# A change to a kernel

A Trainium2 kernel in Tile. Each change is traced through the code before it is run; then its result is given, and at the end why.

## The kernel

This version passes the check below. Parts that the changes do not touch are left out, as marked.

~~~python
from contextlib import ExitStack
import concourse.bass as bass
import concourse.tile as tile
from concourse import mybir
from concourse.masks import make_identity
from concourse._compat import with_exitstack
F32 = mybir.dt.float32
F32R = mybir.dt.float32r
AF = mybir.ActivationFunctionType
ALU = mybir.AluOpType
AX = mybir.AxisListType
PSUM = bass.MemoryType.PSUM
DRAM = bass.MemoryType.DRAM
N = 512
D = 256
NW = 4
EPS = 1e-5
HID = 682
@with_exitstack
def tile_decoder(
    ctx: ExitStack,
    tc: tile.TileContext,
# ... lines 23 to 28 left out
):
    nc = tc.nc
    B = x.shape[0]
    const = ctx.enter_context(tc.tile_pool(name="const", bufs=1))
    ident = const.tile([128, 128], F32, name="ident")
    make_identity(nc, ident)
    nhalf = const.tile([128, 16], F32, name="nhalf")
    nc.vector.memset(nhalf, -0.5)
    drp = ctx.enter_context(tc.tile_pool(name="drp", bufs=2, space=DRAM))
    dr1 = ctx.enter_context(tc.tile_pool(name="dr1", bufs=1, space=DRAM))
    NL = f_w1.shape[0]
    xd = [[dr1.tile([N, D], F32, name=f"xd{s}_{b}") for b in range(B)] for s in range(2 * NL + 2)]
    def tok(a):
        return a.rearrange("(w p) d -> p w d", p=128)
    def mm(out_, a, b_, start, stop):
        nc.tensor.matmul(out_, a, b_, start=start, stop=stop)
    def mm3(out_, terms):
        n = len(terms)
        for i, (a, b_) in enumerate(terms):
            mm(out_, a, b_, i == 0, i == n - 1)
    def passes(ah, al, bh, bl):
        return [(ah, bh), (ah, bl), (al, bh)]
    def load_split(wp, stg, name, src, cols):
        h = wp.tile([128, 2, cols], F32R, name=name + "h", tag=name + "h")
        l = wp.tile([128, 2, cols], F32R, name=name + "l", tag=name + "l")
        v = src.rearrange("(c p) m -> p c m", p=128)
        for c in range(2):
            f = stg.tile([128, cols], F32, name="wst", tag="wst")
            nc.sync.dma_start(out=f, in_=v[:, c])
            nc.scalar.copy(h[:, c], f)
            nc.vector.tensor_tensor(l[:, c], f, h[:, c].bitcast(F32), ALU.subtract)
        return h, l
    def transpose_split(psp, tag, src, hi, lo):
        ps = psp.tile([128, 512], F32, name="trp", tag=tag)
        for w in range(NW):
            nc.tensor.transpose(ps[:, w * 128:(w + 1) * 128], src[:, w, :], ident)
        nc.scalar.copy(hi, ps)
        nc.vector.tensor_tensor(lo, ps, hi.bitcast(F32), ALU.subtract)
    def layer_norm(sp, y, o):
        st = sp.tile([128, NW, 6], F32, name="lnst", tag="lnst")
        mv = sp.tile([128, NW, 2], F32, name="lnmv", tag="lnmv")
        for w in range(NW):
            nc.vector.bn_stats(st[:, w], y[:, w])
            nc.vector.bn_aggr(mv[:, w], st[:, w])
        rstd_scale(sp, mv, y, o)
    def rstd_of(sp, mv):
        rs = sp.tile([128, NW], F32, name="lnrs", tag="lnrs")
        nc.gpsimd.tensor_scalar(rs, mv[:, :, 1], EPS, None, ALU.add)
        nc.gpsimd.tensor_tensor(rs, rs, nhalf[:, :NW], ALU.pow)
        return rs
    def rstd_scale(sp, mv, y, o):
        rs = rstd_of(sp, mv)
        for w in range(NW):
            nc.vector.tensor_scalar(
                o[:, w], y[:, w], mv[:, w, 0:1], rs[:, w:w + 1], ALU.subtract, ALU.mult
            )
    def attentions():
        with ExitStack() as es:
            wp = es.enter_context(tc.tile_pool(name="aw", bufs=1))
            stk = es.enter_context(tc.tile_pool(name="stk", bufs=1))
            stg = es.enter_context(tc.tile_pool(name="awst", bufs=1))
            p2 = es.enter_context(tc.tile_pool(name="ap2", bufs=2))
            p1 = es.enter_context(tc.tile_pool(name="ap1", bufs=1))
            ptp = es.enter_context(tc.tile_pool(name="ptp", bufs=8))
            sp = es.enter_context(tc.tile_pool(name="asm", bufs=3))
            ps_s = es.enter_context(tc.tile_pool(name="ps_s", bufs=2, space=PSUM))
            ps_t = es.enter_context(tc.tile_pool(name="ps_t", bufs=3, space=PSUM))
            ps_o = es.enter_context(tc.tile_pool(name="ps_o", bufs=1, space=PSUM))
            ps_m = es.enter_context(tc.tile_pool(name="ps_m", bufs=2, space=PSUM))
            cs = wp.tile([128, 2, N], F32, name="cs")
            nc.sync.dma_start(out=cs, in_=t_cs.rearrange("t p n -> p t n"))
            NST = 3
            ones = wp.tile([2, N], F32, name="ones")
            nc.vector.memset(ones, 1.0)
            Qst, Kst = [], []
            for i in range(NST):
                q = stk.tile([128, 4, N], F32R, name=f"Qst{i}")
                k = stk.tile([128, 4, N], F32R, name=f"Kst{i}")
# ... lines 107 to 116 left out
            for i in range(2):
                v = stk.tile([128, NW, 16, 32], F32, name=f"Vst{i}")
                nc.gpsimd.memset(v, 1.0)
                Vst.append(v)
            state = {"nst": 0, "nv": 0}
            def load_weights(kind):
                W = {}
                if kind == 0:
                    W["qk"] = load_split(wp, stg, "wqk", s_wqk, 512)
                    W["v"] = load_split(wp, stg, "wv", s_wv, 256)
                    W["p"] = load_split(wp, stg, "wp", s_wp, 256)
                else:
                    h = wp.tile([128, 2, 512], F32R, name="wqkh", tag="wqkh")
                    l = wp.tile([128, 2, 512], F32R, name="wqkl", tag="wqkl")
                    for j, src in enumerate((c_wq, c_wk)):
                        v = src.rearrange("(c p) m -> p c m", p=128)
                        f = stg.tile([128, 2, 256], F32, name="wst2", tag="wst")
                        nc.sync.dma_start(out=f, in_=v)
                        hh = h[:, :, j * 256:(j + 1) * 256]
                        nc.scalar.copy(hh, f)
                        nc.vector.tensor_tensor(
                            l[:, :, j * 256:(j + 1) * 256], f, hh.bitcast(F32), ALU.subtract
                        )
                    W["qk"] = (h, l)
                    W["v"] = load_split(wp, stg, "wv", c_wv, 256)
                    W["p"] = load_split(wp, stg, "wp", c_wo, 256)
                    bqk = wp.tile([128, 4], F32, name="bqk")
                    nc.sync.dma_start(out=bqk, in_=c_bqk)
                    W["bqk"] = bqk
                    bv = wp.tile([128, D], F32, name="bv")
                    nc.sync.dma_start(out=bv, in_=c_bv.to_broadcast([128, D]))
                    W["bv"] = bv
                    bo = wp.tile([128, D], F32, name="bo")
                    nc.sync.dma_start(out=bo, in_=c_bo.to_broadcast([128, D]))
                    W["bo"] = bo
                return W
            def from_dram_T(src, name):
                f = p1.tile([128, 2, N], F32, name="xTf", tag="xTf")
                nc.sync.dma_start(out=f, in_=src.rearrange("(c p) n -> p c n", p=128))
                h = p1.tile([128, 2, N], F32R, name=name + "h", tag=name + "h")
                l = p1.tile([128, 2, N], F32R, name=name + "l", tag=name + "l")
                nc.scalar.copy(h, f)
                nc.gpsimd.tensor_tensor(l, f, h.bitcast(F32), ALU.subtract)
                return h, l
            def proj_stage(kind, b, W):
                S = {}
                if kind == 0:
                    xh, xl = from_dram_T(xT[b], "xq")
                    kh, kl = xh, xl
                    xr = p2.tile([128, NW, D], F32, name="xr", tag="xr")
                    nc.sync.dma_start(out=xr, in_=tok(x[b]))
                    S["res"] = xr
                else:
                    kh, kl = from_dram_T(ctxT[b], "xk")
                    xh = p1.tile([128, 2, N], F32R, name="xqh", tag="xqh")
                    xl = p1.tile([128, 2, N], F32R, name="xql", tag="xql")
                    xr = p2.tile([128, NW, D], F32, name="xr", tag="xr")
                    nc.sync.dma_start(out=xr, in_=tok(xd[0][b]))
                    for c in range(2):
                        transpose_split(
                            ps_m, "m", xr[:, :, c * 128:(c + 1) * 128], xh[:, c], xl[:, c]
                        )
                    nc.gpsimd.tensor_tensor(
                        xr, xr, W["bo"].unsqueeze(1).to_broadcast([128, NW, D]), ALU.add
                    )
                    S["res"] = xr
                wh, wl = W["qk"]
                dh = []
                for j in range(2):
                    sh, sl = (xh, xl) if j == 0 else (kh, kl)
                    hi = p2.tile([128, 2, N], F32R, name="phi", tag="phi")
                    lo = p2.tile([128, 2, N], F32R, name="plo", tag="plo")
                    if kind == 0:
                        A = p1.tile([128, 2, N], F32, name="A", tag="A")
                        T2 = p1.tile([128, 2, N], F32, name="T2", tag="T2")
                    for e in range(2):
                        ps = ps_m.tile([128, N], F32, name="pqk", tag="m")
# ... lines 194 to 200 left out
                        else:
                            bb = W["bqk"][:, j * 2 + e:j * 2 + e + 1]
                            nc.scalar.activation(hi[:, e], ps, AF.Identity, bias=bb)
                            nc.vector.scalar_tensor_tensor(
                                lo[:, e], ps, bb, hi[:, e].bitcast(F32), ALU.add, ALU.subtract
                            )
                    if kind == 0:
# ... lines 208 to 215 left out
                        nc.scalar.copy(hi, A)
                        nc.vector.tensor_tensor(lo, A, hi.bitcast(F32), ALU.subtract)
                    d = drp.tile([16, 2, 8, 2, N], F32, name=f"dh{j}", tag=f"dh{j}")
# ... lines 219 to 223 left out
                    dh.append(d)
                S["stk"] = []
                S["dh"] = dh
                V = Vst[state["nv"] % 2]
                state["nv"] += 1
                vh, vl = W["v"]
                for w in range(NW):
                    ps = ps_m.tile([128, D], F32, name="pv", tag="m")
# ... lines 232 to 244 left out
                S["V"] = V
                S["OT"] = [None, None]
                return S
            def fill_stage(S, half):
                dh = S["dh"]
                if True:
                    i = state["nst"] % NST
                    state["nst"] += 1
                    Q, K = Qst[i], Kst[i]
                    for j, T in enumerate((Q, K)):
                        v = dh[j].rearrange(
                            "(hf g two) r i e n -> hf two (r i e) g n", hf=2, two=2
                        )[half]
                        for par in range(2):
                            r0 = par * 64
                            both, one = (r0 + 16, r0) if j == 0 else (r0, r0 + 32)
                            nc.sync.dma_start(
                                out=T[both:both + 32].bitcast(F32), in_=v[par, 0:32]
                            )
                            nc.sync.dma_start(
                                out=T[one:one + 16].bitcast(F32), in_=v[par, 0:16]
                            )
                    S["stk"].append((Q, K))
            def max_stage(S, half):
                Q, K = S["stk"][half]
                nm = sp.tile([128, NW, 8], F32, name="nm", tag="nm")
                for h8 in range(8):
                    g, par = divmod(h8, 2)
                    r = slice(par * 64, par * 64 + 62)
                    for qc in range(NW):
                        ps = ps_s.tile([128, N], F32, name="pss", tag="s")
                        mm(ps, Q[r, g, qc * 128:qc * 128 + 128], K[r, g, :], True, True)
                        nc.vector.tensor_reduce(
                            nm[:, qc, h8:h8 + 1], ps, AX.X, ALU.max, negate=True
                        )
                pm = ps_m.tile([8, N], F32, name="pm", tag="m")
                for qc in range(NW):
                    nc.tensor.transpose(pm[:, qc * 128:qc * 128 + 128], nm[:, qc, :], ident)
                mh = sp.tile([8, N], F32R, name="mh", tag="mh")
                ml = sp.tile([8, N], F32R, name="ml", tag="ml")
                nc.scalar.copy(mh, pm)
                nc.vector.tensor_tensor(ml, pm, mh.bitcast(F32), ALU.subtract)
                md = drp.tile([2, 8, N], F32, name="md", tag="md")
                nc.sync.dma_start(out=md[0], in_=mh.bitcast(F32))
                nc.sync.dma_start(out=md[1], in_=ml.bitcast(F32))
                for par in range(2):
                    nc.sync.dma_start(
                        out=Q[par * 64 + 62:par * 64 + 64].bitcast(F32),
                        in_=md.rearrange("r (g two) n -> two r g n", two=2)[par],
                    )
            def pv_stage(S, half, scale):
                Q, K = S["stk"][half]
                V = S["V"]
                od = drp.tile([2, 128, N], F32, name="od", tag="od")
                for gi in range(2):
                    po = ps_o.tile([128, N], F32, name="po", tag="o")
                    for kc in range(NW):
                        pts = []
                        for hh in range(4):
                            g, par = gi * 2 + hh // 2, hh % 2
                            r = slice(par * 64, par * 64 + 64)
                            ps = ps_t.tile([128, N], F32, name="pst", tag="t")
                            mm(ps, K[r, g, kc * 128:kc * 128 + 128], Q[r, g, :], True, True)
                            pt = ptp.tile([128, N], F32, name="pt", tag="pt")
                            nc.scalar.activation(pt, ps, AF.Exp, scale=scale)
                            pts.append(pt)
                        for hh in range(4):
                            head = half * 8 + gi * 4 + hh
                            mm(
                                po[hh * 32:hh * 32 + 32, :], V[:, kc, head, :], pts[hh],
                                kc == 0, kc == NW - 1,
                            )
                    ob = p2.tile([128, N], F32, name="ob", tag="ob")
                    nc.scalar.copy(ob, po)
                    nc.sync.dma_start(out=od[gi], in_=ob)
                odv = od.rearrange("g (h r) n -> (g h) r n", r=32)
                sm = sp.tile([128, 32], F32, name="sm", tag="sm")
                nc.sync.dma_start(
                    out=sm, in_=odv[:, 16].rearrange("h (j n) -> h j n", n=32)
                )
                OTr = p2.tile([128, N], F32, name="OTr", tag="OTr")
                nc.sync.dma_start(out=OTr, in_=odv[:, 0:16])
                rs = sp.tile([128, 32], F32, name="rs", tag="rs")
                nc.vector.reciprocal(rs, sm)
                rd = drp.tile([8, N], F32, name="rd", tag="rd")
                nc.sync.dma_start(out=rd.rearrange("h (j n) -> (h j) n", n=32), in_=rs)
                R = p2.tile([128, N], F32, name="R", tag="R")
                nc.sync.dma_start(
                    out=R, in_=rd.unsqueeze(1).to_broadcast([8, 16, N])
                )
                nc.gpsimd.tensor_tensor(OTr, OTr, R, ALU.mult)
                OTh = p2.tile([128, N], F32R, name="OTh", tag=f"OTh{half}")
                OTl = p2.tile([128, N], F32R, name="OTl", tag=f"OTl{half}")
                nc.scalar.copy(OTh, OTr)
                nc.vector.tensor_tensor(OTl, OTr, OTh.bitcast(F32), ALU.subtract)
                S["OT"][half] = (OTh, OTl)
            def end_stage(S, b, W):
                wh, wl = W["p"]
                y = S["res"]
                for w in range(NW):
                    ps = ps_m.tile([128, D], F32, name="pp", tag="m")
                    ts = slice(w * 128, w * 128 + 128)
                    t = []
                    for half in range(2):
                        oh, ol = S["OT"][half]
                        t += passes(oh[:, ts], ol[:, ts], wh[:, half], wl[:, half])
                    mm3(ps, t)
                    nc.vector.tensor_tensor(y[:, w], ps, S["res"][:, w], ALU.add)
                layer_norm(sp, y, y)
                nc.sync.dma_start(out=tok(xd[kind][b]), in_=y)
# ... lines 355 to 358 left out
            Ws = {0: load_weights(0)}
            St = {}
            def begin(i):
                kind, b = seq[i]
                if kind not in Ws:
                    Ws[kind] = load_weights(kind)
                St[i] = proj_stage(kind, b, Ws[kind])
            begin(0)
            fill_stage(St[0], 0)
            max_stage(St[0], 0)
            fill_stage(St[0], 1)
            max_stage(St[0], 1)
            for i in range(len(seq)):
                kind, b = seq[i]
                sc = 0.25 if kind == 0 else 1.0
                nxt = i + 1 < len(seq)
                late = nxt and seq[i + 1] == (1, 0) and B == 1
                if nxt and not late:
                    begin(i + 1)
                    fill_stage(St[i + 1], 0)
                pv_stage(St[i], 0, sc)
                if nxt and not late:
                    max_stage(St[i + 1], 0)
                    fill_stage(St[i + 1], 1)
                pv_stage(St[i], 1, sc)
                end_stage(St[i], b, Ws[kind])
                if late:
                    begin(i + 1)
                    fill_stage(St[i + 1], 0)
                    max_stage(St[i + 1], 0)
                    fill_stage(St[i + 1], 1)
                if nxt:
                    max_stage(St[i + 1], 1)
                del St[i]
    attentions()
    def local_attention(l):
        with ExitStack() as es:
            wp = es.enter_context(tc.tile_pool(name="lw", bufs=1))
            stg = es.enter_context(tc.tile_pool(name="lwst", bufs=2))
            p2 = es.enter_context(tc.tile_pool(name="lp2", bufs=2))
            p3 = es.enter_context(tc.tile_pool(name="lp3", bufs=3))
            sp = es.enter_context(tc.tile_pool(name="lsm", bufs=4))
            ps_m = es.enter_context(tc.tile_pool(name="lps_m", bufs=3, space=PSUM))
            ps_s = es.enter_context(tc.tile_pool(name="lps_s", bufs=2, space=PSUM))
            ps_t = es.enter_context(tc.tile_pool(name="lps_t", bufs=2, space=PSUM))
            ps_o = es.enter_context(tc.tile_pool(name="lps_o", bufs=1, space=PSUM))
            wqh, wql = load_split(wp, stg, "fwqkv", f_wqkv[l], 1536)
            woh = wp.tile([128, 4, D], F32R, name="fwoh")
            wol = wp.tile([128, 4, D], F32R, name="fwol")
            f = stg.tile([128, 4, D], F32, name="wst3", tag="wst")
# ... lines 409 to 411 left out
            mask = wp.tile([128, 2, 256], F32, name="mask")
            nc.sync.dma_start(out=mask, in_=t_mask.rearrange("t p n -> p t n"))
            xp = wp.tile([128, 4, NW, 64], F32, name="xp")
            nc.sync.dma_start(out=xp, in_=t_xp.rearrange("t (w p) d -> p t w d", p=128))
            qk = wp.tile([128, 4, 64], F32, name="qk")
# ... lines 417 to 428 left out
            for b in range(B):
                xs = p2.tile([128, NW, D], F32, name="xs", tag="xs")
                nc.sync.dma_start(out=xs, in_=tok(xd[1 + 2 * l][b]))
                x0h = p2.tile([128, N], F32R, name="x0h", tag="x0h")
                x0l = p2.tile([128, N], F32R, name="x0l", tag="x0l")
                x1h = p2.tile([128, N + 1], F32R, name="x1h", tag="x1h")
                x1l = p2.tile([128, N + 1], F32R, name="x1l", tag="x1l")
# ... lines 436 to 439 left out
                kTh = p2.tile([128, 4, N], F32R, name="kTh", tag="kTh")
                kTl = p2.tile([128, 4, N], F32R, name="kTl", tag="kTl")
                V = p2.tile([128, NW, N], F32, name="V", tag="V")
                for w in range(NW):
                    ts = slice(w * 128, w * 128 + 128)
                    qTh = p3.tile([128, 4, 128], F32R, name="qTh", tag="qTh")
                    qTl = p3.tile([128, 4, 128], F32R, name="qTl", tag="qTl")
                    for j in range(3):
                        ps = ps_m.tile([128, N], F32, name="pqkv", tag="m")
# ... lines 449 to 455 left out
                        sq = p2.tile([128, N], F32, name="sq", tag="sq")
                        nc.scalar.activation(sq, ps, AF.Square)
                        ss = sp.tile([128, 8], F32, name="ss", tag="ss")
# ... lines 459 to 462 left out
                        rn = sp.tile([128, 8], F32, name="rn", tag="rn")
                        nc.gpsimd.tensor_tensor(rn, ss, nhalf[:, :8], ALU.pow)
                        qn = p2.tile([128, 8, 64], F32, name="qn", tag="qn")
# ... lines 466 to 469 left out
                        T2 = p2.tile([128, 8, 64], F32, name="rT2", tag="rT2")
# ... lines 471 to 479 left out
                        T1 = p2.tile([128, 8, 64], F32, name="rT1", tag="rT1")
# ... lines 481 to 484 left out
                        pt = ps_t.tile([128, 4, 128], F32, name="ptr", tag="t")
# ... lines 486 to 496 left out
                    P = p2.tile([128, 8, 256], F32, name="P", tag="P")
                    sm = sp.tile([128, 8], F32, name="lsum", tag="lsum")
                    for h0 in (0, 1, 4, 5):
                        r = slice(h0 % 2 * 64, h0 % 2 * 64 + 64)
                        heads = (h0, h0 + 2)
                        ps = ps_s.tile([128, 2, 256], F32, name="pls", tag="s")
# ... lines 503 to 506 left out
                        ms = p3.tile([128, 2, 256], F32, name="ms", tag="ms")
                        n8 = sp.tile([128, 2], F32, name="n8", tag="n8")
# ... lines 509 to 520 left out
                    rs = sp.tile([128, 8], F32, name="lrs", tag="lrs")
# ... lines 522 to 527 left out
                    PT = p2.tile([128, 8, 2, 128], F32, name="PT", tag="PT")
                    for g in range(4):
                        pt = ps_t.tile([128, 2, 2, 128], F32, name="ptp", tag="t")
# ... lines 531 to 537 left out
                    po = ps_o.tile([128, 4, 128], F32, name="plo", tag="o")
# ... lines 539 to 547 left out
                    OTh = p2.tile([128, 4, 128], F32R, name="LOTh", tag="LOTh")
                    OTl = p2.tile([128, 4, 128], F32R, name="LOTl", tag="LOTl")
                    nc.scalar.copy(OTh, po)
                    nc.vector.tensor_tensor(OTl, po, OTh.bitcast(F32), ALU.subtract)
                    py = ps_m.tile([128, D], F32, name="py", tag="m")
# ... lines 553 to 558 left out
    def feed_forward(l):
        last = l == f_w1.shape[0] - 1
        with ExitStack() as es:
            wp = es.enter_context(tc.tile_pool(name="mw", bufs=1))
            stg = es.enter_context(tc.tile_pool(name="mwst", bufs=1))
            p2 = es.enter_context(tc.tile_pool(name="mp2", bufs=2))
            up = es.enter_context(tc.tile_pool(name="mup", bufs=2))
            sp = es.enter_context(tc.tile_pool(name="msm", bufs=4))
            ps_m = es.enter_context(tc.tile_pool(name="mps_m", bufs=2, space=PSUM))
            ps_g = es.enter_context(tc.tile_pool(name="mps_g", bufs=4, space=PSUM))
            ps_o = es.enter_context(tc.tile_pool(name="mps_o", bufs=2, space=PSUM))
            NC1 = 11 * 128
            w1h = wp.tile([128, 2, NC1], F32R, name="w1h")
            w1l = wp.tile([128, 2, NC1], F32R, name="w1l")
            w1f = stg.tile([128, 2, NC1], F32, name="w1f")
            gb = wp.tile([128, 2, 2], F32, name="gb")
            nc.sync.dma_start(out=gb[:, 0], in_=f_g[l].rearrange("(c p) -> p c", p=128))
            nc.sync.dma_start(out=gb[:, 1], in_=f_b[l].rearrange("(c p) -> p c", p=128))
            b1 = wp.tile([128, 11], F32, name="b1")
# ... lines 578 to 588 left out
            b2 = wp.tile([128, D], F32, name="b2")
# ... lines 590 to 597 left out
            pb = ps_m.tile([128, 11], F32, name="pb", tag="m")
# ... lines 599 to 604 left out
            b1e = wp.tile([128, 11], F32, name="b1e")
# ... lines 606 to 610 left out
            w2h = wp.tile([128, 6, D], F32R, name="w2h")
            w2l = wp.tile([128, 6, D], F32R, name="w2l")
            w2f = stg.tile([128, 6, D], F32, name="w2f")
# ... lines 614 to 622 left out
            for b in range(B):
                hs = p2.tile([128, NW, 128], F32, name="hs", tag="hs")
                nc.vector.memset(hs[0:1, 0], 0.0)
                src = xd[2 + 2 * l][b]
                xs = p2.tile([128, NW, D], F32, name="xs", tag="xs")
# ... lines 628 to 633 left out
                hn = p2.tile([128, 2, NW, 128], F32, name="hn", tag="hn")
                st = sp.tile([128, NW, 2, 6], F32, name="hst", tag="hst")
                mv = sp.tile([128, NW, 2], F32, name="hmv", tag="hmv")
# ... lines 637 to 647 left out
                hTh = p2.tile([128, 2, N], F32R, name="hTh", tag="hTh")
                hTl = p2.tile([128, 2, N], F32R, name="hTl", tag="hTl")
                for c in range(2):
                    transpose_split(ps_m, "m", hn[:, c], hTh[:, c], hTl[:, c])
                xb = p2.tile([128, NW, D], F32, name="xb", tag="xb")
# ... lines 653 to 655 left out
                U = []
                def w1_terms(j, m):
                    t = []
                    for c in range(2):
                        s = slice(j * 128, j * 128 + m)
                        t += passes(w1h[:, c, s], w1l[:, c, s], hTh[:, c], hTl[:, c])
                    return t
                for c in range(6):
                    rows = 128 if c < 5 else 42
                    if c < 5:
                        pa = ps_g.tile([128, N], F32, name="pa", tag="g")
                        mm3(pa, w1_terms(c, 128))
                        pg = ps_g.tile([128, N], F32, name="pg", tag="g")
                        mm3(pg, w1_terms(5 + c, 128))
                        gin, gbias, abias = pg, b1e[:, 5 + c:6 + c], b1e[:, c:c + 1]
                    else:
                        pa = ps_g.tile([128, N], F32, name="pat", tag="g")
# ... lines 673 to 675 left out
                    gg = p2.tile([128, N], F32, name="gg", tag="gg")
# ... lines 677 to 680 left out
                    uh = up.tile([128, N], F32R, name="uh", tag=f"uh{c}")
                    ul = up.tile([128, N], F32R, name="ul", tag=f"ul{c}")
# ... lines 683 to 687 left out
                if last:
                    x0 = p2.tile([128, NW, D], F32, name="x0", tag="x0")
                    nc.sync.dma_start(out=x0, in_=tok(xd[1][b]))
                    nc.gpsimd.tensor_tensor(xb, xb, x0, ALU.add)
                for w in range(NW):
                    ts = slice(w * 128, w * 128 + 128)
                    po = ps_o.tile([128, D], F32, name="po2", tag="o")
# ... lines 695 to 707 left out
def layout(inputs):
# ... lines 709 to 735 left out
    fr = np.tile(fr, (16, 1)).astype(np.float64)
    a["t_cs"] = np.stack([np.cos(fr), np.sin(fr)]).astype(np.float32)
    half = np.arange(0, 64, 2, dtype=np.float32)
# ... lines 739 to 741 left out
    sc = base[None, :] ** ((t - N // 2) / 64.0)[:, None].astype(np.float64)
# ... lines 743 to 753 left out
_ARGS = ["x", "xT", "ctxT", "s_wqk", "s_wv", "s_wp", "c_wq", "c_wk", "c_wv", "c_wo", "c_bqk",
         "c_bv", "c_bo", "f_wqkv", "f_qs", "f_ks", "f_wo", "f_g", "f_b", "f_w1", "f_b1", "f_w2",
         "f_b2", "t_cs", "t_xp", "t_mask"]
def kernel(**inputs):
# ... lines 758 to 762 left out
    for n in _ARGS:
        a = arrays[n]
        args.append(nc.dram_tensor(n, a.shape, mybir.dt.from_np(a.dtype), kind="ExternalInput").ap())
    o = nc.dram_tensor("out", arrays["x"].shape, F32, kind="ExternalOutput").ap()
# ... lines 767 to 771 left out
~~~

## The check

Each version is built for the chip and then run in the instruction-level simulator with its race detector on. The run must end, and the outputs must be finite and agree with the reference within bounds. A version can fail by a data race, a semaphore race, a deadlock, NaN or inf, wrong values, a read of memory that it has not written, or a refusal by the build. The simulator fills memory that was never written with NaN and refuses most reads of bytes that still belong to an earlier tile. Tile gives a tile its slot at its first write; tiles of one tag take their slots in the order in which the code first writes them, while other ready work may be reordered; a deadlock over slots is found when the kernel is built.

## Change 1, to the kernel above

~~~diff
--- before.py
+++ after.py
@@ -77,11 +77,23 @@
         nc.gpsimd.tensor_tensor(rs, rs, nhalf[:, :NW], ALU.pow)
         return rs
     def rstd_scale(sp, mv, y, o):
-        rs = rstd_of(sp, mv)
+        rstd_apply(rstd_of(sp, mv), mv, y, o)
+    def rstd_apply(rs, mv, y, o):
         for w in range(NW):
             nc.vector.tensor_scalar(
                 o[:, w], y[:, w], mv[:, w, 0:1], rs[:, w:w + 1], ALU.subtract, ALU.mult
             )
+    def merge(jobs):
+        items = []
+        for k, (g, n, t0, t1) in enumerate(jobs):
+            for j in range(n):
+                items.append((t0 + (t1 - t0) * (j + 0.5) / n, k, j))
+        items.sort()
+        for _, k, _ in items:
+            next(jobs[k][0], None)
+        for g, *_ in jobs:
+            for _ in g:
+                pass
     def attentions():
         with ExitStack() as es:
             wp = es.enter_context(tc.tile_pool(name="aw", bufs=1))
@@ -118,7 +130,6 @@
                 v = stk.tile([128, NW, 16, 32], F32, name=f"Vst{i}")
                 nc.gpsimd.memset(v, 1.0)
                 Vst.append(v)
-            state = {"nst": 0, "nv": 0}
             def load_weights(kind):
                 W = {}
                 if kind == 0:
@@ -126,8 +137,8 @@
                     W["v"] = load_split(wp, stg, "wv", s_wv, 256)
                     W["p"] = load_split(wp, stg, "wp", s_wp, 256)
                 else:
-                    h = wp.tile([128, 2, 512], F32R, name="wqkh", tag="wqkh")
-                    l = wp.tile([128, 2, 512], F32R, name="wqkl", tag="wqkl")
+                    h = wp.tile([128, 2, 512], F32R, name="wqkh1", tag="wqkh1")
+                    l = wp.tile([128, 2, 512], F32R, name="wqkl1", tag="wqkl1")
                     for j, src in enumerate((c_wq, c_wk)):
                         v = src.rearrange("(c p) m -> p c m", p=128)
                         f = stg.tile([128, 2, 256], F32, name="wst2", tag="wst")
@@ -138,8 +149,8 @@
                             l[:, :, j * 256:(j + 1) * 256], f, hh.bitcast(F32), ALU.subtract
                         )
                     W["qk"] = (h, l)
-                    W["v"] = load_split(wp, stg, "wv", c_wv, 256)
-                    W["p"] = load_split(wp, stg, "wp", c_wo, 256)
+                    W["v"] = load_split(wp, stg, "wv1", c_wv, 256)
+                    W["p"] = load_split(wp, stg, "wp1", c_wo, 256)
                     bqk = wp.tile([128, 4], F32, name="bqk")
                     nc.sync.dma_start(out=bqk, in_=c_bqk)
                     W["bqk"] = bqk
@@ -158,36 +169,46 @@
                 nc.scalar.copy(h, f)
                 nc.gpsimd.tensor_tensor(l, f, h.bitcast(F32), ALU.subtract)
                 return h, l
-            def proj_stage(kind, b, W):
-                S = {}
+            def load_stage(i):
+                kind, b = seq[i]
+                S = St[i] = {"kind": kind, "b": b, "stk": [], "OT": [None, None]}
+                if kind not in Ws:
+                    Ws[kind] = load_weights(kind)
+                S["W"] = Ws[kind]
+                xr = p2.tile([128, NW, D], F32, name="xr", tag="xr")
+                S["res"] = xr
                 if kind == 0:
-                    xh, xl = from_dram_T(xT[b], "xq")
-                    kh, kl = xh, xl
-                    xr = p2.tile([128, NW, D], F32, name="xr", tag="xr")
+                    S["q"] = S["k"] = from_dram_T(xT[b], "xq")
                     nc.sync.dma_start(out=xr, in_=tok(x[b]))
-                    S["res"] = xr
                 else:
-                    kh, kl = from_dram_T(ctxT[b], "xk")
-                    xh = p1.tile([128, 2, N], F32R, name="xqh", tag="xqh")
-                    xl = p1.tile([128, 2, N], F32R, name="xql", tag="xql")
-                    xr = p2.tile([128, NW, D], F32, name="xr", tag="xr")
+                    S["k"] = from_dram_T(ctxT[b], "xk")
                     nc.sync.dma_start(out=xr, in_=tok(xd[0][b]))
-                    for c in range(2):
-                        transpose_split(
-                            ps_m, "m", xr[:, :, c * 128:(c + 1) * 128], xh[:, c], xl[:, c]
-                        )
-                    nc.gpsimd.tensor_tensor(
-                        xr, xr, W["bo"].unsqueeze(1).to_broadcast([128, NW, D]), ALU.add
-                    )
-                    S["res"] = xr
+                yield
+            def proj_stage(i):
+                S = St[i]
+                kind, b, W = S["kind"], S["b"], S["W"]
+                kh, kl = S["k"]
                 wh, wl = W["qk"]
-                dh = []
-                for j in range(2):
-                    sh, sl = (xh, xl) if j == 0 else (kh, kl)
+                S["dh"] = [None, None]
+                for j in (1, 0):
+                    if j == 0 and kind == 1:
+                        xh = p1.tile([128, 2, N], F32R, name="xqh", tag="xqh")
+                        xl = p1.tile([128, 2, N], F32R, name="xql", tag="xql")
+                        xr = S["res"]
+                        for c in range(2):
+                            transpose_split(
+                                ps_m, "m", xr[:, :, c * 128:(c + 1) * 128], xh[:, c], xl[:, c]
+                            )
+                            yield
+                        nc.gpsimd.tensor_tensor(
+                            xr, xr, W["bo"].unsqueeze(1).to_broadcast([128, NW, D]), ALU.add
+                        )
+                        S["q"] = (xh, xl)
+                    sh, sl = S["k"] if j else S["q"]
                     hi = p2.tile([128, 2, N], F32R, name="phi", tag="phi")
                     lo = p2.tile([128, 2, N], F32R, name="plo", tag="plo")
+                    A = p1.tile([128, 2, N], F32, name="A", tag="A")
                     if kind == 0:
-                        A = p1.tile([128, 2, N], F32, name="A", tag="A")
                         T2 = p1.tile([128, 2, N], F32, name="T2", tag="T2")
                     for e in range(2):
                         ps = ps_m.tile([128, N], F32, name="pqk", tag="m")
@@ -200,10 +221,8 @@
                             nc.scalar.copy(A[:, e], ps)
                         else:
                             bb = W["bqk"][:, j * 2 + e:j * 2 + e + 1]
-                            nc.scalar.activation(hi[:, e], ps, AF.Identity, bias=bb)
-                            nc.vector.scalar_tensor_tensor(
-                                lo[:, e], ps, bb, hi[:, e].bitcast(F32), ALU.add, ALU.subtract
-                            )
+                            nc.scalar.activation(A[:, e], ps, AF.Identity, bias=bb)
+                        yield
                     if kind == 0:
                         nc.gpsimd.tensor_tensor(
                             T2, A, cs[:, 1:2].to_broadcast([128, 2, N]), ALU.mult
@@ -213,19 +232,18 @@
                         )
                         nc.gpsimd.tensor_tensor(A[:, 0], A[:, 0], T2[:, 1], ALU.subtract)
                         nc.gpsimd.tensor_tensor(A[:, 1], A[:, 1], T2[:, 0], ALU.add)
-                        nc.scalar.copy(hi, A)
-                        nc.vector.tensor_tensor(lo, A, hi.bitcast(F32), ALU.subtract)
+                        yield
+                    nc.scalar.copy(hi, A)
+                    nc.gpsimd.tensor_tensor(lo, A, hi.bitcast(F32), ALU.subtract)
                     d = drp.tile([16, 2, 8, 2, N], F32, name=f"dh{j}", tag=f"dh{j}")
                     for r, s in enumerate((hi, lo)):
                         nc.sync.dma_start(
                             out=d[:, r].rearrange("h i e n -> h i (e n)"),
                             in_=s.bitcast(F32).rearrange("p e n -> p (e n)"),
                         )
-                    dh.append(d)
-                S["stk"] = []
-                S["dh"] = dh
-                V = Vst[state["nv"] % 2]
-                state["nv"] += 1
+                    S["dh"][j] = d
+                    yield
+                V = S["V"] = Vst[i % 2]
                 vh, vl = W["v"]
                 for w in range(NW):
                     ps = ps_m.tile([128, D], F32, name="pv", tag="m")
@@ -242,105 +260,141 @@
                             V[:, w, :, 0:16], pv,
                             W["bv"].rearrange("p (h d) -> p h d", d=16), ALU.add,
                         )
-                S["V"] = V
-                S["OT"] = [None, None]
-                return S
-            def fill_stage(S, half):
+                    yield
+            def fill_stage(i, half):
+                S = St[i]
                 dh = S["dh"]
-                if True:
-                    i = state["nst"] % NST
-                    state["nst"] += 1
-                    Q, K = Qst[i], Kst[i]
-                    for j, T in enumerate((Q, K)):
-                        v = dh[j].rearrange(
-                            "(hf g two) r i e n -> hf two (r i e) g n", hf=2, two=2
-                        )[half]
-                        for par in range(2):
-                            r0 = par * 64
-                            both, one = (r0 + 16, r0) if j == 0 else (r0, r0 + 32)
-                            nc.sync.dma_start(
-                                out=T[both:both + 32].bitcast(F32), in_=v[par, 0:32]
+                k = (2 * i + half) % NST
+                for j, T in ((1, Kst[k]), (0, Qst[k])):
+                    v = dh[j].rearrange(
+                        "(hf g two) r i e n -> hf two (r i e) g n", hf=2, two=2
+                    )[half]
+                    for par in range(2):
+                        r0 = par * 64
+                        both, one = (r0 + 16, r0) if j == 0 else (r0, r0 + 32)
+                        nc.sync.dma_start(
+                            out=T[both:both + 32].bitcast(F32), in_=v[par, 0:32]
+                        )
+                        nc.sync.dma_start(
+                            out=T[one:one + 16].bitcast(F32), in_=v[par, 0:16]
+                        )
+                S["stk"].append((Qst[k], Kst[k]))
+                yield
+            def max_stage(i, half):
+                Q, K = St[i]["stk"][half]
+                for gi in range(2):
+                    nm = sp.tile([128, 4, NW], F32, name="nm", tag="nm")
+                    for hh in range(4):
+                        g, par = gi * 2 + hh // 2, hh % 2
+                        r = slice(par * 64, par * 64 + 62)
+                        for qc in range(NW):
+                            ps = ps_s.tile([128, N], F32, name="pss", tag="s")
+                            mm(ps, Q[r, g, qc * 128:qc * 128 + 128], K[r, g, :], True, True)
+                            nc.vector.tensor_reduce(
+                                nm[:, hh, qc:qc + 1], ps, AX.X, ALU.max, negate=True
                             )
-                            nc.sync.dma_start(
-                                out=T[one:one + 16].bitcast(F32), in_=v[par, 0:16]
-                            )
-                    S["stk"].append((Q, K))
-            def max_stage(S, half):
-                Q, K = S["stk"][half]
-                nm = sp.tile([128, NW, 8], F32, name="nm", tag="nm")
-                for h8 in range(8):
-                    g, par = divmod(h8, 2)
-                    r = slice(par * 64, par * 64 + 62)
-                    for qc in range(NW):
-                        ps = ps_s.tile([128, N], F32, name="pss", tag="s")
-                        mm(ps, Q[r, g, qc * 128:qc * 128 + 128], K[r, g, :], True, True)
-                        nc.vector.tensor_reduce(
-                            nm[:, qc, h8:h8 + 1], ps, AX.X, ALU.max, negate=True
-                        )
-                pm = ps_m.tile([8, N], F32, name="pm", tag="m")
-                for qc in range(NW):
-                    nc.tensor.transpose(pm[:, qc * 128:qc * 128 + 128], nm[:, qc, :], ident)
-                mh = sp.tile([8, N], F32R, name="mh", tag="mh")
-                ml = sp.tile([8, N], F32R, name="ml", tag="ml")
-                nc.scalar.copy(mh, pm)
-                nc.vector.tensor_tensor(ml, pm, mh.bitcast(F32), ALU.subtract)
-                md = drp.tile([2, 8, N], F32, name="md", tag="md")
-                nc.sync.dma_start(out=md[0], in_=mh.bitcast(F32))
-                nc.sync.dma_start(out=md[1], in_=ml.bitcast(F32))
-                for par in range(2):
+                            yield
+                    pm = ps_m.tile([16, 128], F32, name="pm", tag="m")
+                    nc.tensor.transpose(pm, nm.rearrange("p h c -> p (h c)"), ident)
+                    mhl = sp.tile([16, 2, 128], F32R, name="mhl", tag="mhl")
+                    nc.scalar.copy(mhl[:, 0], pm)
+                    nc.vector.tensor_tensor(
+                        mhl[:, 1], pm, mhl[:, 0].bitcast(F32), ALU.subtract
+                    )
+                    md = drp.tile([2, 2, 2, N], F32, name="md", tag="md")
                     nc.sync.dma_start(
-                        out=Q[par * 64 + 62:par * 64 + 64].bitcast(F32),
-                        in_=md.rearrange("r (g two) n -> two r g n", two=2)[par],
+                        out=md.rearrange("r g two (c n) -> (g two c) r n", c=NW),
+                        in_=mhl.bitcast(F32),
                     )
-            def pv_stage(S, half, scale):
-                Q, K = S["stk"][half]
-                V = S["V"]
-                od = drp.tile([2, 128, N], F32, name="od", tag="od")
-                for gi in range(2):
-                    po = ps_o.tile([128, N], F32, name="po", tag="o")
-                    for kc in range(NW):
-                        pts = []
-                        for hh in range(4):
-                            g, par = gi * 2 + hh // 2, hh % 2
-                            r = slice(par * 64, par * 64 + 64)
-                            ps = ps_t.tile([128, N], F32, name="pst", tag="t")
-                            mm(ps, K[r, g, kc * 128:kc * 128 + 128], Q[r, g, :], True, True)
-                            pt = ptp.tile([128, N], F32, name="pt", tag="pt")
-                            nc.scalar.activation(pt, ps, AF.Exp, scale=scale)
-                            pts.append(pt)
-                        for hh in range(4):
-                            head = half * 8 + gi * 4 + hh
-                            mm(
-                                po[hh * 32:hh * 32 + 32, :], V[:, kc, head, :], pts[hh],
-                                kc == 0, kc == NW - 1,
-                            )
+                    for par in range(2):
+                        nc.sync.dma_start(
+                            out=Q[par * 64 + 62:par * 64 + 64, 2 * gi:2 * gi + 2].bitcast(F32),
+                            in_=md[:, :, par],
+                        )
+                    yield
+            def pv_all():
+                pend = []
+                for i in range(len(seq)):
+                    scale = 0.25 if seq[i][0] == 0 else 1.0
+                    for half in range(2):
+                        S = St[i]
+                        Q, K = S["stk"][half]
+                        V = S["V"]
+                        S["od", half] = drp.tile([2, 128, N], F32, name="od", tag="od")
+                        for gi in range(2):
+                            S["po", half, gi] = ps_o.tile([128, N], F32, name="po", tag="o")
+                            for kc in range(NW):
+                                pts = []
+                                for hh in range(4):
+                                    g, par = gi * 2 + hh // 2, hh % 2
+                                    r = slice(par * 64, par * 64 + 64)
+                                    ps = ps_t.tile([128, N], F32, name="pst", tag="t")
+                                    mm(ps, K[r, g, kc * 128:kc * 128 + 128], Q[r, g, :], True, True)
+                                    pt = ptp.tile([128, N], F32, name="pt", tag="pt")
+                                    nc.scalar.activation(pt, ps, AF.Exp, scale=scale)
+                                    pts.append(pt)
+                                    if hh < 3:
+                                        yield
+                                if pend:
+                                    pend.pop()()
+                                pend.append(
+                                    lambda S=S, V=V, half=half, gi=gi, kc=kc, pts=pts: pv_mm(
+                                        S, V, half, gi, kc, pts
+                                    )
+                                )
+                                yield
+                pend.pop()()
+                yield
+            def pv_mm(S, V, half, gi, kc, pts):
+                po = S["po", half, gi]
+                for hh in (3, 0, 1, 2):
+                    head = half * 8 + gi * 4 + hh
+                    mm(
+                        po[hh * 32:hh * 32 + 32, :], V[:, kc, head, :], pts[hh],
+                        kc == 0, kc == NW - 1,
+                    )
+                if kc == NW - 1:
                     ob = p2.tile([128, N], F32, name="ob", tag="ob")
                     nc.scalar.copy(ob, po)
+                    od = S["od", half]
                     nc.sync.dma_start(out=od[gi], in_=ob)
-                odv = od.rearrange("g (h r) n -> (g h) r n", r=32)
-                sm = sp.tile([128, 32], F32, name="sm", tag="sm")
-                nc.sync.dma_start(
-                    out=sm, in_=odv[:, 16].rearrange("h (j n) -> h j n", n=32)
-                )
-                OTr = p2.tile([128, N], F32, name="OTr", tag="OTr")
-                nc.sync.dma_start(out=OTr, in_=odv[:, 0:16])
+                    if gi == 1:
+                        odv = od.rearrange("g (h r) n -> (g h) r n", r=32)
+                        sm = sp.tile([128, 32], F32, name="sm", tag="sm")
+                        nc.sync.dma_start(
+                            out=sm, in_=odv[:, 16].rearrange("h (j n) -> h j n", n=32)
+                        )
+                        OTr = p2.tile([128, N], F32, name="OTr", tag="OTr")
+                        nc.sync.dma_start(out=OTr, in_=odv[:, 0:16])
+                        S["nrm", half] = (sm, OTr)
+            def norm_a(i, half):
+                S = St[i]
+                sm, OTr = S["nrm", half]
                 rs = sp.tile([128, 32], F32, name="rs", tag="rs")
                 nc.vector.reciprocal(rs, sm)
                 rd = drp.tile([8, N], F32, name="rd", tag="rd")
                 nc.sync.dma_start(out=rd.rearrange("h (j n) -> (h j) n", n=32), in_=rs)
                 R = p2.tile([128, N], F32, name="R", tag="R")
-                nc.sync.dma_start(
-                    out=R, in_=rd.unsqueeze(1).to_broadcast([8, 16, N])
-                )
+                nc.sync.dma_start(out=R, in_=rd.unsqueeze(1).to_broadcast([8, 16, N]))
+                S["R", half] = R
+                yield
+            def norm_b(i, half):
+                S = St[i]
+                sm, OTr = S["nrm", half]
+                R = S["R", half]
                 nc.gpsimd.tensor_tensor(OTr, OTr, R, ALU.mult)
                 OTh = p2.tile([128, N], F32R, name="OTh", tag=f"OTh{half}")
                 OTl = p2.tile([128, N], F32R, name="OTl", tag=f"OTl{half}")
                 nc.scalar.copy(OTh, OTr)
-                nc.vector.tensor_tensor(OTl, OTr, OTh.bitcast(F32), ALU.subtract)
+                nc.gpsimd.tensor_tensor(OTl, OTr, OTh.bitcast(F32), ALU.subtract)
                 S["OT"][half] = (OTh, OTl)
-            def end_stage(S, b, W):
-                wh, wl = W["p"]
+                yield
+            def end_stage(i):
+                S = St[i]
+                wh, wl = S["W"]["p"]
                 y = S["res"]
+                st = sp.tile([128, NW, 6], F32, name="lnst", tag="lnst")
+                mv = sp.tile([128, NW, 2], F32, name="lnmv", tag="lnmv")
                 for w in range(NW):
                     ps = ps_m.tile([128, D], F32, name="pp", tag="m")
                     ts = slice(w * 128, w * 128 + 128)
@@ -349,47 +403,52 @@
                         oh, ol = S["OT"][half]
                         t += passes(oh[:, ts], ol[:, ts], wh[:, half], wl[:, half])
                     mm3(ps, t)
-                    nc.vector.tensor_tensor(y[:, w], ps, S["res"][:, w], ALU.add)
-                layer_norm(sp, y, y)
-                nc.sync.dma_start(out=tok(xd[kind][b]), in_=y)
+                    nc.vector.tensor_tensor(y[:, w], ps, y[:, w], ALU.add)
+                    nc.vector.bn_stats(st[:, w], y[:, w])
+                    nc.vector.bn_aggr(mv[:, w], st[:, w])
+                    yield
+                rs = rstd_of(sp, mv)
+                yield
+                rstd_apply(rs, mv, y, y)
+                nc.sync.dma_start(out=tok(xd[S["kind"]][S["b"]]), in_=y)
+                del St[i]
+                yield
             seq = []
             for kind in range(2):
                 for b in range(B):
                     seq.append((kind, b))
-            Ws = {0: load_weights(0)}
+            Ws = {}
             St = {}
-            def begin(i):
-                kind, b = seq[i]
-                if kind not in Ws:
-                    Ws[kind] = load_weights(kind)
-                St[i] = proj_stage(kind, b, Ws[kind])
-            begin(0)
-            fill_stage(St[0], 0)
-            max_stage(St[0], 0)
-            fill_stage(St[0], 1)
-            max_stage(St[0], 1)
-            for i in range(len(seq)):
-                kind, b = seq[i]
-                sc = 0.25 if kind == 0 else 1.0
-                nxt = i + 1 < len(seq)
-                late = nxt and seq[i + 1] == (1, 0) and B == 1
-                if nxt and not late:
-                    begin(i + 1)
-                    fill_stage(St[i + 1], 0)
-                pv_stage(St[i], 0, sc)
-                if nxt and not late:
-                    max_stage(St[i + 1], 0)
-                    fill_stage(St[i + 1], 1)
-                pv_stage(St[i], 1, sc)
-                end_stage(St[i], b, Ws[kind])
-                if late:
-                    begin(i + 1)
-                    fill_stage(St[i + 1], 0)
-                    max_stage(St[i + 1], 0)
-                    fill_stage(St[i + 1], 1)
-                if nxt:
-                    max_stage(St[i + 1], 1)
-                del St[i]
+            L = len(seq)
+            pv = pv_all()
+            def take(g, n):
+                for _ in range(n):
+                    next(g)
+                    yield
+            NP = {0: 10 + 2, 1: 10 + 2}
+            merge([(load_stage(0), 1, 0, 0), (proj_stage(0), 12, 0.1, 0.4)])
+            merge([(fill_stage(0, 0), 1, 0, 0), (max_stage(0, 0), 34, 0, 1)]
+                  + ([(load_stage(1), 1, 0.5, 0.5)] if L > 1 else []))
+            merge([(fill_stage(0, 1), 1, 0, 0)])
+            for i in range(L):
+                nxt = i + 1 < L
+                merge(
+                    [(take(pv, 32), 32, 0, 1), (max_stage(i, 1), 34, 0, 1)]
+                    + ([(norm_a(i - 1, 1), 1, 0.25, 0.25), (norm_b(i - 1, 1), 1, 0.5, 0.5),
+                        (end_stage(i - 1), 6, 0.6, 1)] if i else [])
+                    + ([(proj_stage(i + 1), 12, 0, 0.6), (fill_stage(i + 1, 0), 1, 0.7, 0.7)]
+                       if nxt else [])
+                )
+                merge(
+                    [(take(pv, 32), 32, 0, 1),
+                     (norm_a(i, 0), 1, 0.25, 0.25), (norm_b(i, 0), 1, 0.5, 0.5)]
+                    + ([(fill_stage(i + 1, 1), 1, 0.1, 0.1), (max_stage(i + 1, 0), 34, 0, 1)]
+                       if nxt else [])
+                    + ([(load_stage(i + 2), 1, 0.2, 0.2)] if i + 2 < L else [])
+                )
+            merge([(pv, 1, 0, 0)])
+            merge([(norm_a(L - 1, 1), 1, 0, 0), (norm_b(L - 1, 1), 1, 0.1, 0.1),
+                   (end_stage(L - 1), 6, 0.2, 1)])
     attentions()
     def local_attention(l):
         with ExitStack() as es:
~~~

### Trace

1. The hunks, in order.
- `rstd_scale` is split. `rstd_apply` is new, and so is `merge`, which sorts generator steps by time.
- `state` goes. Weights of kind 1 get tags `wqkh1`, `wqkl1`, `wv1*`, `wp1*`.
- `load_stage(i)` takes over the loads: `xr` (pool `p2`, bufs=2), `xTf`, and `xq` or `xk`.
- `proj_stage(i)` runs K before Q. It transposes `xr` for kind 1 through `ps_m` tag `m` (bufs=2), and `A` now serves both kinds.
- `fill_stage` uses slot `(2 * i + half) % NST`.
- `max_stage` works in two groups: `nm` [128,4,4], `pm` [16,128], `mhl`, `md` [2,2,2,N].
- `pv_all` and `pv_mm` defer the P·V matmuls by one kc. `norm_a`, `norm_b` and `end_stage` become generators.
- The driver is now a chain of `merge` calls.

2. `merge` and the step counts. A group of `pv_all` yields three times for hh 0..2 and once after the append, so 4 per kc, 16 per gi and 32 per half, which is what `take(pv, 32)` draws. `max_stage` yields 2·(16+1) = 34. `proj_stage` kind 0 yields (2+1+1)·2+4 = 12; kind 1 yields 3 for j=1, 2+2+1 = 5 for j=0, and 4 for V, again 12. `end_stage` yields 4+1+1 = 6. All agree with the driver, and `merge` drains leftovers.

3. Do the Q/K stacks get overwritten early? i=0 uses k=0 and 1; i=1 uses 2 and 0; i=2 uses 1 and 2. `fill_stage(1, 1)` writes k=0 in the second merge of i=0, while the scores of (0,0) were all issued in the first merge. `fill_stage(2, 0)` writes k=1 in the first merge of i=1, after the scores of (0,1). In program order each reader precedes the overwrite, and the tile dependencies order them.

4. Is the max layout right? `nm[:, hh, qc]` flattens to row hh·4+qc, and hh = 2·g'+par, so rows read (g', two, c), which is the `"r g two (c n) -> (g two c) r n"` view of `md`. The row DMA has `md[:, :, par]` as [r, g, n] against Q rows 62..63 of a block and two g columns: [2,2,512] on both sides. The VectorE subtract has one PSUM input, `pm`. Nothing wrong there.

5. Deferred P·V. The last `pv_mm` of a half runs at the fourth step of the next take, time 3.5/32 ≈ 0.11. `norm_a` is at 0.25, so `S["nrm", half]` exists. `V = S["V"] = Vst[i % 2]` for i+1 is rewritten from proj step 9, time 0.6·8.5/12 ≈ 0.43, later than that last read of the same V at 0.11. The order `(3, 0, 1, 2)` writes four different 32-partition quadrants; the Trainium skill's PSUM page makes the zero region bank × written quadrants, so the groups do not clear each other's bits.

6. New engine choices. `nc.gpsimd.tensor_tensor(lo, A, hi.bitcast(F32), ...)` and the `OTl` one have only SBUF operands, which GpSimd may use. `A` is filled from PSUM by ScalarE. Legal.

7. Who holds `xr`, and for how long? `xr = p2.tile(..., tag="xr")` has two slots. xr(0) is loaded before the loop, and xr(1) in the second prologue merge. `load_stage(i + 2)` sits at time 0.2 of the second merge of iteration i: for i=0 its DMA is the first write of xr(2), which needs the slot of xr(0). The last uses of xr(0) are in `end_stage(0)`: `nc.vector.tensor_tensor(y[:, w], ps, y[:, w], ALU.add)` and the store of `y`. That runs in the first merge of iteration 1, times 0.6 to 1. So xr(i+2) must stay unwritten until `end_stage(i)` is over. Alone this is only a delay, since other ready work may pass it. The former driver had at most xr(i) and xr(i+1) alive.

8. Can `end_stage(i)` finish without xr(i+2)? In the first merge of iteration i+1, `proj_stage(i + 2)` is at 0 to 0.6 and `end_stage(i)` at 0.6 to 1. If i+2 is of kind 1, proj calls `transpose_split(ps_m, "m", xr[:, :, ...], ...)`, reading xr(i+2). Its first transpose is proj step 4, time 0.6·3.5/12 ≈ 0.18, and it makes the first write of an `m` tile. The `pp` tiles of `end_stage(i)` are also tag `m` and come from 0.65 onward.

Tiles of one tag are first written in code order, so `pp` cannot be written before that `trp` tile. The circle is: `trp` needs xr(i+2); xr(i+2) needs the slot of xr(i); xr(i) is released after `end_stage(i)`; `end_stage(i)` needs a `pp` tile; `pp` comes after `trp`. A second `m` slot does not help, because the order of first writes is what binds.

9. Does it arise for the batch? `seq` has B entries of kind 0, then B of kind 1. With B = 3, i+2 = 3 is kind 1 at i = 1: xr(3) waits on `end_stage(1)`, which waits behind the transposes of `proj_stage(3)`. For every B ≥ 2 some i+2 ≥ B exists with i ≥ 0.

With B = 2 there is a further arc. `load_stage(2)` reads `xd[0][0]` in iteration 0, ahead of the store by `end_stage(0)` in iteration 1. In code order the store follows a read that itself waits for xr(0), which that store still uses.

10. B = 1. Then L = 2 and no `load_stage(i + 2)` is made. But `load_stage(1)` in the prologue reads `tok(xd[0][0])` before `end_stage(0)` writes it, and the old `late` branch for `B == 1` is gone. That would be a read of unwritten DRAM. B is the batch size of the input `x` (`B = x.shape[0]`), which the printed lines do not give.

11. Remaining places. Kind-1 weights have separate tags, so kind 0's stay alive for late `end_stage` calls. `xqh` of `load_stage(i + 2)` follows its last reader in `proj_stage(i + 1)`, issued in the earlier merge. The left-out lines of `proj_stage` take no part in the circle.

12. Weighing. No batch size leaves the printed order sound. For B ≥ 2 the `xr` slots and the `m` tag close a circle on every schedule, to be found at the build; for B = 1 the premature read of `xd[0][0]` comes instead. The `load_stage(i + 2)` line has effect only for batches above one, and the `late` branch shows B = 1 as the special case, so the forecast is a deadlock over slots, with the unwritten read as the alternative.

Verdict before the run: it deadlocks (chance of passing: 4 in 100).

### Result

The version deadlocked.

~~~text
DeadlockException: Deadlock detected!
Tile xr_5507 (needed by I-5514, InstDMACopy from kernel.py::185) is waiting for a slot of tag 'xr' (without tag= or offset=, a tile's tag is its name) of pool 'ap2' (bufs=2); all of that tag's slots are held by xr_3943, xr_4707.
Tile xkh_6281 (needed by I-6283, InstTensorCopy from kernel.py::169) is waiting for a slot of tag 'xkh' (without tag= or offset=, a tile's tag is its name) of pool 'ap1' (bufs=1); all of that tag's slots are held by xkh_5510.
Tile xTf_7050 (needed by I-7051, InstDMACopy from kernel.py::166) is waiting for a slot of tag 'xTf' (without tag= or offset=, a tile's tag is its name) of pool 'ap1' (bufs=1); all of that tag's slots are held by xTf_6279.
If the tiles on a line above must be live at the same time, raise bufs= for their tag or give some of them another tag.
  line 826, in kernel: with tile.TileContext(nc) as tc:
~~~

## Trying a fix

Steps 7 and 8 found it. Tile `xr_5507` is the first kind-1 residual, loaded beside `xkh_5510`; `xr_3943` and `xr_4707` hold both slots of `ap2`. The `xkh` and `xTf` lines queue behind it. Three residuals overlap, so `xr` needs three slots.

~~~diff
--- before.py
+++ after.py
@@ -176,5 +176,5 @@
                     Ws[kind] = load_weights(kind)
                 S["W"] = Ws[kind]
-                xr = p2.tile([128, NW, D], F32, name="xr", tag="xr")
+                xr = p1.tile([128, NW, D], F32, name="xr", tag=f"xr{i % 3}")
                 S["res"] = xr
                 if kind == 0:
@@ -210,5 +210,5 @@
                     A = p1.tile([128, 2, N], F32, name="A", tag="A")
                     if kind == 0:
-                        T2 = p1.tile([128, 2, N], F32, name="T2", tag="T2")
+                        T2 = p1.tile([128, 2, N], F32, name="T2", tag="xTf")
                     for e in range(2):
                         ps = ps_m.tile([128, N], F32, name="pqk", tag="m")
~~~

`load_stage(i + 3)` reuses the slot of `xr(i)` only after `end_stage(i)` in code order, so no wait points forward. The printed tiles nearly fill 208 KiB per partition. The third residual adds 4 KiB; `T2` on tag `xTf` returns it, since every `xTf` is split before `T2` is written and the next load follows that projection. The three kind-1 loads imply B of at least 3, so `xd[0][b]` is stored before its load. Space remains the main risk. Chance of passing: 84 in 100.

The patched version passed the check.

The pass confirms that a third `xr` slot breaks the circle, and that the pools fit; it was not run on a chip. The patch cures the fault and keeps the prefetch. It gives up one overlap: `T2` shares the slot of `xTf`, so a later `xTf` load waits for the last use of `T2`. No run tested that hunk alone. For B = 1 or 2 the early read of `xd[0][0]` remains to mend.

## Why change 1 failed

The deciding rule, from the check's description, is that tiles of one tag are first written in code order, and a tile gets its slot at that write. A second `m` slot therefore cannot let `pp` pass an earlier `trp`.

Before the change `end_stage(St[i], ...)` preceded `begin(i + 2)`, so two `xr` slots sufficed.

On a chip. The build stops while the instructions are being ordered, so no program exists and nothing reaches a chip.

The trace in hindsight. Steps 7 and 8 decided it, and the pass with three `xr` slots bears them out.

Step 8 is false in "from 0.65 onward": the first `pp` comes at 0.6 + 0.4·0.5/6 ≈ 0.633. The order after 0.175 stands.



Steps 9 and 10 left B open, since the printed lines do not give it. The message settles that: three kind-1 loads appear in it, so B is at least 3. The early reads of `xd[0][0]` for B = 1 and B = 2 were not reached. The patched version still has them at those sizes; not run.

To carry over. When a rewrite prefetches a tile further ahead, count how many tiles of its tag are live from first write to last use against `bufs`. Then check whether the stage that frees the oldest one waits, directly or through the order of another tag's first writes, for work that needs the newest.
